# A change to a kernel

A Trainium2 kernel in raw Bass. Each change is traced through the code before it is run; then its result is given, and at the end why.

## The inputs

The reference program's inputs, by name, type and shape:

~~~text
x: float32 [8, 1024, 64]
adj: float32 [1024, 1024]
L0_gnn_H: float32 [1024, 64]
L0_gnn_W: float32 [64, 64]
L0_gnn_W_ind: float32 [64, 64]
L0_gnn_a_node: float32 [64]
L0_gnn_a_gn: float32 [64]
L0_gnn_a_ge: float32 [64]
L0_gnn_fcW: float32 [64, 128]
L0_gnn_fcb: float32 [128]
L0_gnn_av: float32 [128]
L1_gnn_Wh: float32 [8, 64, 128]
L1_gnn_bh: float32 [8, 128]
L1_gnn_W_out: float32 [1024, 64]
L1_gnn_b_out: float32 [64]
~~~

## The kernel

This version passes the check below. Parts that the changes do not touch are left out, as marked.

~~~python
from contextlib import ExitStack
import concourse.bass as bass
from concourse import mybir
FP32, FP16, BF16, I32 = mybir.dt.float32, mybir.dt.float16, mybir.dt.bfloat16, mybir.dt.int32
ALU, ACT, AX = mybir.AluOpType, mybir.ActivationFunctionType, mybir.AxisListType
RMAX = bass.bass_isa.ReduceOp.max
P = 128
B = 8
N = 1024
F = 64
T = N // P
BP = B // 2
BF = B * F
E = 64
HEADS = 8
HID = 128
HALF = 512
WCOL = 2 * P + 2
MASKED = -1e30
XS = 64.0
PSC = 16384.0
GTOP = 4.0
HTOP = 30000.0
EPS = 1e-5
FAST_SLOTS = 10
def residual_graph_layers(nc, a, out, stop=None):
    ctx = ExitStack()
    with ctx:
        sems = {}
        def s(name):
            if name not in sems:
                sems[name] = ctx.enter_context(nc.semaphore(name))
            return sems[name]
# ... lines 34 to 38 left out
        adj_mask = sb("adj_mask", [P, T, N], BF16)
        g_hi = sb("g_hi", [P, HEADS, P], FP16)
        g_lo = sb("g_lo", [P, HEADS, P], FP16)
        fold16 = sb("fold16", [P, P], FP16)
        fold = sb("fold", [P, P])
        h_unit = sb("h_unit", [P, 1])
        h_inv = sb("h_inv", [P, 1])
        h_scale = sb("h_scale", [P, 1])
        z_scale = sb("z_scale", [P, 1])
        g_scale = sb("g_scale", [P, HEADS])
        w_out = sb("w_out", [P, HEADS, P])
        bh = sb("bh", [P, HEADS])
# ... lines 51 to 55 left out
        proj = sb("proj", [P, T, BP, WCOL], c=L0)
        adjT = sb("adjT", [P, T, N], c=L0)
        x_t = sb("x_t", [P, BP, N], c=L0)
        industry = x_t[:].rearrange("p a (t q) -> p (a t) q", t=2)
        g_sum = adjT[:, 0:T // 2, :].rearrange("p a (t q) -> p (a t) q", t=2)
        tmp_a = sb("tmp_a", [P, 2, N], c=L0)
        tmp_b = sb("tmp_b", [P, 2, N], c=L0)
        tmp_c = sb("tmp_c", [P, 2, N], c=L0)
        tmp_d = sb("tmp_d", [P, 2, N], c=L0)
# ... lines 65 to 68 left out
        w_block = sb("w_block", [P, WCOL], c=L0)
        node_block = sb("node_block", [P, P], c=L0)
        w_all = sb("w_all", [P, HEADS, P], c=L0)
# ... lines 72 to 76 left out
        ones = sb("ones", [P, P], c=L0)
        g_abs = sb("g_abs", [P, HEADS], c=L0)
        w_norm = sb("w_norm", [P, HEADS], c=L0)
        b_abs = sb("b_abs", [P, HEADS], c=L0)
        h_top = sb("h_top", [P, F], c=L0)
        g_max = sb("g_max", [P, HEADS], c=L0)
        g_inv = sb("g_inv", [P, HEADS], c=L0)
        mask_t = sb("mask_t", [P, N], c=L0)
        edge_bias = sb("edge_bias", [P, N], BF16, c=L0)
        rank = sb("rank", [E, N], c=L0)
# ... lines 87 to 89 left out
        edge_max = sb("edge_max", [P, BP], c=L0)
        edge_sum = sb("edge_sum", [P, BP], c=L0)
        edge_inv = sb("edge_inv", [P, BP], c=L0)
        agg = sb("agg", [E, B, F], c=L0)
        agg_t = sb("agg_t", [F, BF], c=L0)
        he_r = sb("he_r", [F, BF], c=L0)
        he_e = sb("he_e", [F, BF], c=L0)
# ... lines 97 to 104 left out
        coef_sum = sb("coef_sum", [P, T, B], c=L0)
        sel = (mask_t[0:E, :], adjT[0:E, T - 1, :])
        max_all = sb("max_all", [P, 1], c=L0)
        max_one = sb("max_one", [P, 1], c=L0)
        max_count = sb("max_count", [1, 1], I32, c=L0)
        deg = sb("deg", [P, T], c=L0)
        av_row = sb("av_row", [P, 2, 31], c=L0)
        L0.close()
        ax = sb("ax", [P, B, N], FP16)
        x2 = sb("x2", [P, B, T, P], FP16)
        y_hi = sb("y_hi", [P, 2, N], FP16)
        y_lo = sb("y_lo", [P, 2, N], FP16)
        masked = sb("masked", [P, 2, N])
        probs = sb("probs", [P, 2, N])
        pt_hi = sb("pt_hi", [P, 2, T, HALF], FP16)
        pt_lo = sb("pt_lo", [P, 2, T, HALF], FP16)
# ... lines 121 to 124 left out
        osum = sb("osum", [P, 2, HALF])
        onorm = sb("onorm", [P, HALF])
        w2 = sb("w2", [P, P])
        zc = sb("zc", [P, 2, HALF])
        zm = sb("zm", [P, 2, HALF])
        cat = sb("cat", [P, HEADS, N])
        pt_sq = pt_hi[:].rearrange("p a m n -> p (a m n)").bitcast(FP32).rearrange("p (c f) -> p c f", f=F)
        ps = ctx.enter_context(nc.psum_tensor("ps", [P, 8, HALF], FP32))
        def h_of(t, lo=0, hi=BP):
            return proj[:, t, lo:hi, 0:P]
# ... lines 135 to 139 left out
        def pair_scores(pe, j):
            src, row = j // 16, j % 16
            pe.wait_ge(s("pair_tanh"), j + 1)
            nc.tensor.matmul(ps[0:16, 7, :], av_row[:, src, 15 - row:31 - row], tmp_c[:, j % 2, 0:HALF],
                             start=(j == 0), stop=(j == 31), skip_group_check=True).then_inc(s("pair_score"), 1)
        chained = [0]
        def link(ins):
            chained[0] += 1
            ins.then_inc(s("dve_chain"), 1)
            nc.vector.wait_ge(s("dve_chain"), chained[0])
        def layer_norm_dve(dve, tag, xs, sq):
            v = nc.vector
            link(v.tensor_reduce(ln_mean[:], xs, axis=AX.X, op=ALU.add))
            link(v.tensor_scalar(ln_mean[:], ln_mean[:], 1.0 / F, None, ALU.mult))
            v.tensor_tensor(xs, xs, ln_mean[:].unsqueeze(2).to_broadcast([P, T * B, F]), ALU.subtract).then_inc(s(tag + "centred"), 1)
            dve.wait_ge(s(tag + "square"), 1)
            link(v.tensor_reduce(ln_var[:], sq, axis=AX.X, op=ALU.add))
            v.tensor_scalar(ln_var[:], ln_var[:], 1.0 / F, EPS, ALU.mult, ALU.add).then_inc(s(tag + "var"), 1)
            dve.wait_ge(s(tag + "sqrt"), 1)
            link(v.reciprocal(ln_var[:], ln_var[:]))
        block = ctx.enter_context(nc.Block())
        @block.sync
        def _(sp):
            sp.dma_start(ident[:], a["consts"][:, 0:P]).then_inc(s("consts_in"), 16)
            sp.dma_start(tri[:], a["consts"][:, P:P + E]).then_inc(s("consts_in"), 16)
            sp.dma_start(slot_no[:], a["consts"][:, P + E:P + 2 * E]).then_inc(s("consts_in"), 16)
            for b in range(B):
                sp.dma_start(x_nat[:, :, b, :], a["x"][b].rearrange("(t p) f -> p t f", p=P)).then_inc(s("x_in"), 16)
            for half in range(2):
# ... lines 169 to 176 stand in the diff
                sp.dma_start(tmp_d[:, t % 2, :], a["adj"][t * P:t * P + P, :]).then_inc(s(f"adj_in{t % 2}"), 16)
            if stop != "x1":
                sp.wait_ge(s("x1_ready"), 2)
                for half in range(2):
                    sp.dma_start(w2[half * F:half * F + F, :], a["Wh"][0]).then_inc(s("w2_in"), 16)
                with sp.Fori(1, B * HEADS) as head:
                    sp.wait_ge(s("projected"), 2 * head + 1)
                    for half in range(2):
                        sp.dma_start(w2[half * F:half * F + F, :], a["Wh"][bass.ds(head % HEADS, 1)].rearrange("a f d -> (a f) d")).then_inc(s("w2_in"), 16)
                for q in range(4):
                    sp.wait_ge(s("ln1_out"), q + 1)
                    sp.dma_start(out[2 * q:2 * q + 2].rearrange("b (t p) f -> p b t f", p=P), x1[:, 2 * q:2 * q + 2]).then_inc(s("out_stored"), 16)
                sp.wait_ge(s("out_stored"), 64)
            if stop == "x1":
                sp.wait_ge(s("x1_ready"), 2)
                sp.wait_ge(s("wo_in"), 80)
                sp.dma_start(out.rearrange("b (t p) f -> p b t f", p=P), x1[:]).then_inc(s("out_stored"), 16)
                sp.wait_ge(s("out_stored"), 16)
        @block.scalar
        def _(act):
# ... lines 197 to 200 left out
            for half in range(2):
                r = slice(half * F, half * F + F)
                act.dma_start(w_block[r, half * F:half * F + F], a["W"]).then_inc(s("wb_in"), 16)
                act.dma_start(w_block[r, P + half * F:P + half * F + F], a["W_ind"]).then_inc(s("wb_in"), 16)
                act.dma_start(fc_w[r, :], a["fcW"]).then_inc(s("fc_in"), 16)
                act.dma_start(w_all[:, :, r], a["WhT"].rearrange("h d f -> d h f")).then_inc(s("wh_in"), 16)
                act.dma_start(w_out[:, :, r], a["W_out"].rearrange("(h d) f -> d h f", d=HID)).then_inc(s("wo_in"), 16)
            act.dma_start(fc_b[:], a["fcb"]).then_inc(s("fc_in"), 16)
            act.dma_start(av[:], a["av"]).then_inc(s("fc_in"), 16)
            act.dma_start(a_ge[:], a["a_ge"]).then_inc(s("fc_in"), 16)
# ... lines 211 to 216 stand in the diff
                    act.wait_ge(s("w_square"), h)
# ... lines 218 to 234 stand in the diff
                    act.wait_ge(s("edge_tr"), bp)
                act.activation(tmp_b[:, 0, :], tmp_a[:, 0, :], ACT.Exp, scale=-1.0, bias=edge_max[:, bp:bp + 1],
                               accum_out=edge_sum[:, bp:bp + 1]).then_inc(s("edge_exp"), 1)
                act.wait_ge(s("edge_tr"), bp + 1)
                if bp:
                    act.wait_ge(s("agg_made"), bp)
                act.activation(tmp_c[:, 0, :], ps[:, 6:8, :], ACT.Copy).then_inc(s("edge_tr_out"), 1)
            act.wait_ge(s("aggt_out"), 1)
            act.activation(he_r[:], agg_t[:], ACT.Relu).then_inc(s("he_re"), 1)
            act.activation(he_e[:], agg_t[:], ACT.Exp).then_inc(s("he_re"), 1)
            act.wait_ge(s("he_hid"), 1)
            act.wait_ge(s("fc_in"), 80)
            act.wait_ge(s("deg_sum"), T)
            act.activation(tmp_b[:, 1, 0:BF], ps[:, 5, :], ACT.Tanh, bias=fc_b[:]).then_inc(s("he_tanh"), 1)
            def pair(js):
                for j in js:
# ... lines 251 to 253 left out
                    act.activation(tmp_c[:, j % 2, 0:HALF], ps[:, 4 + j % 2, :], ACT.Tanh, bias=fc_b[:]).then_inc(s("pair_tanh"), 1)
            pair(range(16))
            def slots(tag, start, end):
# ... lines 257 to 266 left out
                def relu_exp(m, c):
                    act.wait_ge(s(tag + "z"), 4 * m + c + 1)
                    act.wait_ge(s(tag + "v"), 4 * m + c + 1)
                    act.activation(tmp_b[:, c % 2, :], tmp_a[:, c % 2, :], ACT.Relu).then_inc(s(tag + "relu"), 1)
                    act.activation(tmp_c[:, c % 2, :], tmp_a[:, c % 2, :], ACT.Exp).then_inc(s(tag + "exp"), 1)
# ... lines 272 to 301 left out
            act.activation(tmp_b[0:16, 0, 0:HALF], ps[0:16, 7, :], ACT.Tanh, scale=0.5).then_inc(s("pair_th"), 1)
            layer_norm_act(act, "ln0_", g_sum.rearrange("p t (b f) -> p (t b) f", b=B),
# ... lines 304 to 308 left out
            def exp(v, t):
# ... lines 310 to 313 left out
                act.activation(probs[:, t % 2, :], masked[:, t % 2, :], ACT.Exp, scale=-1.0, bias=neg_max[:, t % 2:t % 2 + 1],
                               accum_out=sums[:, t:t + 1]).then_inc(s("probs"), 1)
            def hi(v, t):
# ... lines 317 to 319 left out
                act.activation(pt_hi[:, t // 4, :, t % 4 * P:t % 4 * P + P],
                               ps[:, 2 + 2 * (t % 2):4 + 2 * (t % 2), :].rearrange("p a (m n) -> p (a m) n", n=P), ACT.Copy, scale=PSC).then_inc(s("hi"), 1)
            def take_sum(v, cc):
                act.wait_ge(s("pv"), 4 * (2 * v + cc) + 12)
                act.wait_ge(s("normed"), 2 * v + cc + 1)
                act.activation(osum[:, cc, :], ps[:, 6, :], ACT.Copy).then_inc(s("osum"), 1)
            def take_proj(v, cc, out_unit):
# ... lines 327 to 329 left out
                if out_unit:
                    act.activation(zc[:, cc, :], ps[:, 7, :], ACT.Identity, scale=z_scale[:], bias=b_out[:]).then_inc(s("z"), 1)
                else:
                    act.activation(zc[:, cc, :], ps[:, 7, :], ACT.Identity, scale=1.0 / (XS * PSC), bias=bh[:, bass.ds(v % HEADS, 1)]).then_inc(s("z"), 1)
            def take_y(v, cc):
# ... lines 335 to 338 left out
                act.activation(at(y_hi, v % 2, slice(cc * HALF, cc * HALF + HALF)), ps[:, 7, :], ACT.Copy).then_inc(s("y_hi"), 1)
            def take_h(q, cc):
                act.wait_ge(s("h_made"), 2 * q + cc + 3)
                act.nop(nofuse=True)
                act.activation(at(ax, q, slice(cc * HALF, cc * HALF + HALF)), ps[:, 7, :], ACT.Copy, scale=h_inv[:]).then_inc(s("h_hi"), 1)
# ... lines 344 to 373 left out
            for b in range(B):
                act.wait_ge(s("xt16"), b + 1)
                act.activation(ax[:, b, :], ps[:, b % 2, :].bitcast(FP16), ACT.Copy).then_inc(s("ax"), 1)
# ... lines 377 to 393 left out
            for b in range(B):
                act.wait_ge(s("h_t"), b + 1)
                act.activation(x2[:, b], ps[:, b % 2, :].bitcast(FP16), ACT.Copy).then_inc(s("h_x2"), 1)
# ... lines 397 to 399 left out
            exp(v0, 0)
            unit(v0, first=True, out_unit=True)
            with act.Fori(v0 + 1, v0 + B - 1) as v:
                unit(v, out_unit=True)
            unit(v0 + B - 1, last=True, out_unit=True)
            drain(v0 + B - 1, True)
            layer_norm_act(act, "ln1_", pt_sq, x1[:].rearrange("p b t f -> p (b t) f"))
        @block.tensor
        def _(pe):
            pe.wait_ge(s("w_in"), 48)
# ... lines 410 to 419 stand in the diff
                if q >= 4:
                    pe.wait_ge(s(f"xt_out{q % 2}"), (q - 4) // 2 + 1)
                for i in range(4):
                    t = (q % 2) * 4 + i
                    last = nc.tensor.transpose(ps[:, q % 4, i * P:i * P + P],
                                               x_nat[:, t, q // 2 * 2:q // 2 * 2 + 2, :].rearrange("p b f -> p (b f)"), ident[:])
                last.then_inc(s("xt_made"), 1)
            pe.wait_ge(s("xt_out0"), BP)
            pe.wait_ge(s("xt_out1"), BP)
            pe.wait_ge(s("w_ready"), 1)
            for i in range(T * BP):
                if i >= 4:
# ... lines 432 to 440 stand in the diff
                last = nc.tensor.matmul(ps[0:E, 6 + c, :], ones[0:E, 0:E], mask_t[0:E, c * HALF:c * HALF + HALF], start=True, stop=True)
            last.then_inc(s("cnt_made"), 1)
            pe.wait_ge(s("eff_made"), 1)
            for c in range(2):
                last = nc.tensor.matmul(ps[0:E, 6 + c, :], tri[0:E, :], tmp_a[0:E, 1, c * HALF:c * HALF + HALF], start=True, stop=True)
            last.then_inc(s("rank_made"), 1)
            pe.wait_ge(s("g_out"), 1)
# ... lines 448 to 453 stand in the diff
                for m in range(T):
                    last = nc.tensor.matmul(ps[:, 2 + t % 2, :], adjT[:, m, t * P:t * P + P], proj[:, m, :, P:2 * P], start=(m == 0), stop=(m == T - 1))
                last.then_inc(s("ind_made"), 1)
            for bp in range(BP):
                if bp:
                    pe.wait_ge(s("edge_lk"), bp)
                for c in range(2):
                    last = nc.tensor.matmul(ps[:, 4 + c, :], node_block[:], x_t[:, bp, c * HALF:c * HALF + HALF], start=True, stop=True)
                last.then_inc(s("edge_s"), 1)
                if bp == 0:
                    pe.wait_ge(s("adjT_in"), 16 * T)
                industry_sum(2 * bp)
                pe.wait_ge(s("edge_exp"), bp + 1)
                if bp:
                    pe.wait_ge(s("edge_tr_out"), bp)
                for t in range(T):
# ... lines 470 to 475 stand in the diff
                for t in range(T):
                    last = nc.tensor.matmul(ps[:, 0, bp * P:bp * P + P], tmp_c[:, 0, t * P:t * P + P], proj[:, t, bp, 0:P], start=(t == 0), stop=(t == T - 1))
                last.then_inc(s("agg_made"), 1)
            pe.wait_ge(s("agg_out"), 2 * BP)
            for b in range(B):
                last = nc.tensor.transpose(ps[0:F, 4, b * E:b * E + E], agg[:, b, :], ident[0:E, 0:E])
            last.then_inc(s("aggt_made"), 1)
            pe.wait_ge(s("he_made"), 1)
            pe.wait_ge(s("fc_in"), 80)
            nc.tensor.matmul(ps[:, 5, :], fc_w[0:F, :], he_r[:], start=True, stop=True).then_inc(s("he_hid"), 1)
            pe.wait_ge(s("he_tanh"), 1)
            for b in range(B):
                nc.tensor.matmul(ps[0:E, 7, b:b + 1], agg_t[:, b * E:b * E + E], a_ge[:], start=True, stop=True)
                nc.tensor.matmul(ps[0:E, 7, 8 + b:9 + b], tmp_b[:, 1, b * E:b * E + E], av[:], start=True, stop=True)
            pe.wait_ge(s("av_all_made"), 1)
            nc.tensor.matmul(ps[:, 6, :], av_all[:], tmp_b[:, 1, 0:BF], start=True, stop=True).then_inc(s("se_made"), 1)
# ... lines 492 to 494 left out
            def pair(q):
                src = (industry, g_sum)[q // 4]
                bp = q % 4
                if q >= 2:
                    pe.wait_ge(s("pair_t_out"), q - 1)
                for t in range(T):
                    last = nc.tensor.transpose(ps[:, 2 * (q % 2) + t // 4, t % 4 * P:t % 4 * P + P], src[:, t, bp * P:bp * P + P], ident[:])
# ... lines 502 to 505 left out
                for i in range(4):
# ... lines 507 to 511 left out
                    nc.tensor.matmul(ps[:, 4 + j % 2, :], fc_w[r, :], tmp_d[r, q % 2, c * HALF:c * HALF + HALF], start=True, stop=True).then_inc(s("pair_hid"), 1)
# ... lines 513 to 553 left out
                pe.wait_ge(s("max_count"), 1)
                many = pe.value_load(max_count[0:1, 0:1], min_val=0, max_val=E)
                with pe.If(many > start):
                    pe.wait_ge(s("f_g"), 4 * start + 2)
                    pe.wait_ge(s("f_csum"), start + 1)
                    slots("s_", start, end)
                    pe.wait_ge(s("s_g"), 4 * (end - start) + 2)
                    pe.wait_ge(s("s_csum"), end - start + 1)
            slots("f_", 0, FAST_SLOTS)
            rest(FAST_SLOTS, E)
# ... lines 564 to 571 stand in the diff
            for i in range(4):
                last = nc.tensor.transpose(ps[:, 6, i * 16:i * 16 + 16], tmp_b[0:16, 1, i * P:i * P + P], ident[0:16, 0:16])
            last.then_inc(s("pair_wgt_t"), 1)
            if stop == "x1":
                return
            def at(w, i, *rest):
                return w[(slice(None), i) + rest] if isinstance(i, int) else w[(slice(None), bass.ds(i, 1)) + rest].squeeze(1)
            def batch_of(v, out_unit):
                return v - B * HEADS if out_unit else v // HEADS
            def scores(v, t, out_unit):
# ... lines 582 to 584 left out
                for part, y in enumerate((y_hi, y_lo)):
                    for c in range(2):
                        last = nc.tensor.matmul(ps[:, c, :], at(y, v % 2, slice(t * P, t * P + P)),
                                                at(ax, batch_of(v, out_unit), slice(c * HALF, c * HALF + HALF)),
# ... lines 589 to 604 left out
            def repeat_inverse(v, cc):
                pe.wait_ge(s("rinv"), 2 * v + cc + 3)
                for i in range(4):
                    last = nc.tensor.transpose(ps[:, 7, i * P:i * P + P], rinv[:, 4 * cc + i:4 * cc + i + 1].to_broadcast([P, P]), ident[:])
# ... lines 609 to 614 left out
            def make_y(v, cc, out_unit):
                x_t_parts = at(ax, batch_of(v, out_unit), slice(cc * HALF, cc * HALF + HALF))
                if out_unit:
                    nc.tensor.matmul(ps[:, 7, :], fold16[:], x_t_parts, start=True, stop=True).then_inc(s("y"), 1)
                else:
                    nc.tensor.matmul(ps[:, 7, :], at(g_hi, v % HEADS, slice(0, P)), x_t_parts, start=True, stop=False)
                    nc.tensor.matmul(ps[:, 7, :], at(g_lo, v % HEADS, slice(0, P)), x_t_parts, start=False, stop=True).then_inc(s("y"), 1)
            def make_h(q, cc):
                pe.wait_ge(s("cat"), 2 * HEADS * q + 2 * HEADS + cc + 1)
                for h in range(HEADS):
                    last = nc.tensor.matmul(ps[:, 7, :], w_out[:, h, :], cat[:, h, cc * HALF:cc * HALF + HALF], start=(h == 0), stop=(h == HEADS - 1))
# ... lines 626 to 681 left out
            pe.wait_ge(s("wo_in"), 80)
# ... lines 683 to 739 left out
        def _(dve):
            v = nc.vector
            v.memset(w_block[:], 0.0).then_inc(s("w_block_zero"), 1)
            link(v.memset(node_block[:], 0.0))
            v.memset(ones[:], 1.0).then_inc(s("ones_made"), 1)
            dve.wait_ge(s("consts_in"), 48)
            v.tensor_copy(ident16[:], ident[:])
            for dup in range(2):
                v.tensor_tensor(fold[:, dup * F:dup * F + F], ident[:, 0:F], ident[:, F:P], ALU.add)
                v.tensor_tensor(fold16[:, dup * F:dup * F + F], ident[:, 0:F], ident[:, F:P], ALU.add)
            dve.wait_ge(s("wa_made"), 1)
            dve.wait_ge(s("w_block_zero"), 1)
            for half in range(2):
                r = slice(half * F, half * F + F)
                v.tensor_copy(w_block[r, 2 * P + half:2 * P + half + 1], ps[r, 4, 1:2])
                v.tensor_copy(node_block[r, half * F:half * F + F], ps[r, 4, 0:1].to_broadcast([F, F])).then_inc(s("wa_out"), 1)
            dve.wait_ge(s("wb_in"), 64)
            dve.wait_ge(s("wa_out"), 2)
            v.nop().then_inc(s("w_ready"), 1)
# ... lines 759 to 804 stand in the diff
            v.tensor_tensor(rank[:], ps[0:E, 6:8, :].rearrange("p a b -> p (a b)"), tmp_a[0:E, 1, :], ALU.mult).then_inc(s("rank_out"), 1)
            link(v.memset(max_all[:], 0.0))
            dve.wait_ge(s("rank_out"), 1)
            v.tensor_reduce(max_all[0:E, :], rank[:], axis=AX.X, op=ALU.max).then_inc(s("max_all"), 1)
            dve.wait_ge(s("hn_in"), 16)
            link(v.tensor_scalar(mask_n[:], mask_n[:], 0.0, None, ALU.is_gt))
            link(v.tensor_reduce(node_cnt[:], mask_n[:], axis=AX.X, op=ALU.add))
# ... lines 812 to 826 stand in the diff
                    dve.wait_ge(s("edge_exp"), bp)
                e_s = ps[:, 4:6, :].rearrange("p a b -> p (a b)")
                link(v.tensor_copy(tmp_a[:, 1, :], e_s))
                v.scalar_tensor_tensor(tmp_a[:, 1, :], e_s, 0.2, tmp_a[:, 1, :], ALU.mult, ALU.max).then_inc(s("edge_lk"), 1)
                dve.wait_ge(s("edge_lk"), bp + 1)
# ... lines 832 to 837 stand in the diff
                dve.wait_ge(s("agg_made"), bp + 1)
                for half in range(2):
                    r = slice(half * F, half * F + F)
                    v.tensor_scalar(agg[:, 2 * bp + half, :], ps[r, 0, bp * P + half * F:bp * P + half * F + F], edge_inv[r, bp:bp + 1], None, ALU.mult).then_inc(s("agg_out"), 1)
            dve.wait_ge(s("aggt_made"), 1)
            v.tensor_copy(agg_t[:], ps[0:F, 4, :]).then_inc(s("aggt_out"), 1)
            dve.wait_ge(s("he_re"), 2)
            link(v.scalar_tensor_tensor(he_r[:], he_e[:], 1.0, he_r[:], ALU.min, ALU.add))
            v.tensor_scalar(he_r[:], he_r[:], -1.0, None, ALU.add).then_inc(s("he_made"), 1)
            dve.wait_ge(s("fc_in"), 80)
            link(v.memset(av_row[:], 0.0))
            v.tensor_scalar(av_row[:, 0, 15:16], av[:], -1.0, None, ALU.mult).then_inc(s("av_row"), 1)
            v.tensor_copy(av_row[:, 1, 15:16], av[:]).then_inc(s("av_row"), 1)
            v.tensor_copy(av_all[:], av[:].to_broadcast([P, P])).then_inc(s("av_all_made"), 1)
# ... lines 852 to 854 left out
            dve.wait_ge(s("max_one"), 1)
            v.tensor_copy(max_count[:], max_one[0:1, :]).then_inc(s("max_count"), 1)
            v.tensor_scalar(av_all[:], ident[:], -1.0, None, ALU.mult).then_inc(s("neg_ident"), 1)
            def pair(q):
# ... lines 859 to 861 left out
                v.tensor_copy(tmp_d[:, q % 2, :], ps[:, 2 * (q % 2):2 * (q % 2) + 2, :].rearrange("p a b -> p (a b)")).then_inc(s("pair_t_out"), 1)
            se = ps[:, 6, :].rearrange("p (b e) -> p b e", b=B)
            tse = [tmp_a[:, i, 0:BF].rearrange("p (b e) -> p b e", b=B) for i in range(2)]
            for t in range(T):
                if t % 2 == 0:
                    pair(t // 2)
                link(v.tensor_tensor(tse[t % 2], se, mask_n[:, t, :].unsqueeze(1).to_broadcast([P, B, E]), ALU.add))
                link(v.tensor_reduce(se_max[:, t, :], tse[t % 2], axis=AX.X, op=ALU.max))
            def slots(tag, start, end):
# ... lines 871 to 874 left out
                def select(m, u):
# ... lines 876 to 879 left out
                    v.tensor_scalar(sel[u], rank[:], column, None, ALU.is_equal).then_inc(s(tag + "sel"), 1)
                def scores(m):
                    ex = ps[:, 4, 0:T * 17].rearrange("p (t c) -> p t c", t=T)
                    hn = proj[:, :, :, 2 * P:2 * P + 2]
                    dve.wait_ge(s(tag + "extra"), m + 1)
                    dve.wait_ge(s(tag + "th"), m + 1)
                    v.tensor_tensor(bl[:].rearrange("p t (a b) -> p t a b", a=BP), ex[:, :, 0:8].rearrange("p t (a b) -> p t a b", a=BP), hn, ALU.add).then_inc(s(tag + "bl"), 1)
                    dve.wait_ge(s(tag + "coef"), m + 1)
                    v.tensor_tensor(sx[:], ex[:, :, 8:16], se_max[:], ALU.subtract).then_inc(s(tag + "extra_read"), 1)
                    v.tensor_scalar(vb[:], ex[:, :, 16:17].rearrange("p t a -> p (t a)"), -MASKED, MASKED, ALU.mult, ALU.add).then_inc(s(tag + "extra_read"), 1)
                    dve.wait_ge(s(tag + "extra_read"), 2 * m + 3)
                    v.tensor_tensor(sx[:], sx[:], vb[:].unsqueeze(2).to_broadcast([P, T, B]), ALU.add).then_inc(s(tag + "sx"), 1)
                def weight(m, u):
# ... lines 893 to 895 left out
                    v.tensor_scalar(wgt[:, u], th[:], -0.5, 0.5, ALU.mult, ALU.add).then_inc(s(tag + "wgt"), 1)
                def blend(m, u, c):
# ... lines 898 to 901 left out
                    for i in range(2):
                        t = 2 * c + i
                        w3 = wgt[:, u, t, :].unsqueeze(2).to_broadcast([P, B, F])
                        last = v.tensor_tensor(tmp_a[:, c % 2, i * HALF:i * HALF + HALF].rearrange("p (b f) -> p b f", b=B),
                                               ps[:, 2 * (c % 2) + i, :].rearrange("p (b f) -> p b f", b=B), w3, ALU.mult)
                    last.then_inc(s(tag + "zw"), 1)
                    dve.wait_ge(s(tag + "zw"), j + 3)
                    zz = tmp_a[:, c % 2, :].rearrange("p (i a b) -> p i a b", i=2, a=BP)
                    v.tensor_tensor(zz, zz, proj[:, 2 * c:2 * c + 2, :, 0:P], ALU.add).then_inc(s(tag + "z"), 1)
                def elu(m, c):
# ... lines 912 to 914 left out
                    v.scalar_tensor_tensor(tmp_d[:, c % 2, :], tmp_c[:, c % 2, :], 1.0, tmp_b[:, c % 2, :], ALU.min, ALU.add).then_inc(s(tag + "v"), 1)
# ... lines 916 to 943 left out
                many = dve.value_load(max_count[0:1, 0:1], min_val=0, max_val=E)
                with dve.If(many > start):
                    dve.wait_ge(s("f_g"), 4 * start + 2)
                    dve.wait_ge(s("f_csum"), start + 1)
                    slots("s_", start, end)
                    dve.wait_ge(s("s_g"), 4 * (end - start) + 2)
                    dve.wait_ge(s("s_csum"), end - start + 1)
            slots("f_", 0, FAST_SLOTS)
            rest(FAST_SLOTS, E)
            dve.wait_ge(s("f_g"), 4 * FAST_SLOTS + 2)
# ... lines 954 to 965 stand in the diff
            dve.wait_ge(s("pair_wgt_t"), 1)
            link(v.tensor_copy(wgt[:, 0].rearrange("p (c i) b -> p c i b", c=2), ps[:, 6, 0:T * B].rearrange("p (i b c) -> p c i b", b=B, c=2)))
            link(v.tensor_tensor(g4, g4, wgt[:, 0].rearrange("p t b -> p (t b)").unsqueeze(2).to_broadcast([P, T * B, F]), ALU.mult))
            x4 = x_nat[:].rearrange("p t b f -> p (t b) f")
            link(v.tensor_tensor(i4, i4, x4, ALU.add))
            link(v.tensor_tensor(i4, i4, g4, ALU.add))
            layer_norm_dve(dve, "ln0_", i4, g4)
            for b2 in range(2):
                v.tensor_tensor(x1[:, 4 * b2:4 * b2 + 4, :, :].rearrange("p b t f -> p t b f") if False else x1[:, 4 * b2:4 * b2 + 4, :, :].transpose([0, 2, 1, 3]),
                                industry.rearrange("p t (b f) -> p t b f", b=B)[:, :, 4 * b2:4 * b2 + 4, :],
                                ln_var[:].rearrange("p (t b) -> p t b", b=B)[:, :, 4 * b2:4 * b2 + 4].unsqueeze(3).to_broadcast([P, T, 4, F]), ALU.mult).then_inc(s("x1_ready"), 1)
# ... lines 977 to 980 left out
            def mask(v, t):
# ... lines 982 to 984 left out
                nc.vector.tensor_tensor_reduce(out=masked[:, t % 2, :], in0=ps[:, 0:2, :].rearrange("p a b -> p (a b)"), in1=adj_mask[:, t, :], scale=cur_scale[:],
                                               scalar=3e38, op0=ALU.add, op1=ALU.min, accum_out=neg_max[:, t % 2:t % 2 + 1]).then_inc(s("masked"), 1)
            def lo(v, t):
                dve.wait_ge(s("hi"), 8 * v + t + 1)
                where = (slice(None), t // 4, slice(None), slice(t % 4 * P, t % 4 * P + P))
                nc.vector.scalar_tensor_tensor(pt_lo[where], ps[:, 2 + 2 * (t % 2):4 + 2 * (t % 2), :].rearrange("p a (m n) -> p (a m) n", n=P), PSC,
                                               pt_hi[where], ALU.mult, ALU.subtract).then_inc(s("lo"), 1)
            def invert(v, cc):
                dve.wait_ge(s("probs"), 8 * v + 4 * cc + 6)
                dve.wait_ge(s("rinv_rows"), 2 * v + cc + 1)
                nc.vector.reciprocal(rinv[:, 4 * cc:4 * cc + 4], sums[:, 4 * cc:4 * cc + 4]).then_inc(s("rinv"), 1)
            def normalise(v, cc):
# ... lines 997 to 999 left out
                nc.vector.tensor_tensor(onorm[:], osum[:, cc, :], ps[:, 7, :], ALU.mult).then_inc(s("normed"), 1)
            def take_y(v, cc):
                half = slice(cc * HALF, cc * HALF + HALF)
                dve.wait_ge(s("y_hi"), 2 * v + cc + 1)
                nc.vector.tensor_tensor(at(y_lo, v % 2, half), ps[:, 7, :], at(y_hi, v % 2, half), ALU.subtract).then_inc(s("y_out"), 1)
            def take_h(q, cc):
                dve.wait_ge(s("h_hi"), 2 * q + cc + 1)
                half = slice(cc * HALF, cc * HALF + HALF)
                low = ax[F:P, q, half] if isinstance(q, int) else ax[F:P, bass.ds(q, 1), half].squeeze(1)
                nc.vector.scalar_tensor_tensor(low, ps[F:P, 7, :], h_inv[F:P, :], low, ALU.mult, ALU.subtract).then_inc(s("h_lo"), 1)
            def unit(v, first=False, last=False, out_unit=False, h_batch=None):
                for t in range(T):
                    if t < 7:
                        mask(v, t + 1)
                    elif not last:
                        if not out_unit:
                            dve.wait_ge(s("masked"), 8 * v + 9)
                            nc.vector.tensor_copy(cur_scale[:], g_scale[:, bass.ds((v + 1) % HEADS, 1)]).then_inc(s("cur_scale"), 1)
# ... lines 1018 to 1047 left out
            for b in range(B):
                nc.vector.tensor_scalar(x2[:, b, :, 0:F], x1[:, b], XS, None, ALU.mult).then_inc(s("x2"), 1)
                dve.wait_ge(s("x2"), 2 * b + 1)
                nc.vector.scalar_tensor_tensor(x2[:, b, :, F:P], x1[:, b], XS, x2[:, b, :, 0:F], ALU.mult, ALU.subtract).then_inc(s("x2"), 1)
            nc.vector.tensor_copy(cur_scale[:], g_scale[:, 0:1]).then_inc(s("cur_scale"), 1)
# ... lines 1053 to 1072 left out
            nc.vector.tensor_copy(cur_scale[:], h_scale[:]).then_inc(s("cur_scale"), 1)
# ... lines 1074 to 1080 left out
            unit(v0 + B - 1, last=True, out_unit=True)
            drain(v0 + B - 1)
            for b in range(B):
                dve.wait_ge(s("zo"), b + 1)
                nc.vector.tensor_tensor(x1[:, b], x1[:, b], ps[:, b, :].rearrange("p (t f) -> p t f", f=F), ALU.add).then_inc(s("x1_done"), 1)
            dve.wait_ge(s("x1_done"), B)
            xf = x1[:].rearrange("p b t f -> p (b t) f")
            layer_norm_dve(dve, "ln1_", xf, pt_sq)
            for q in range(4):
                nc.vector.tensor_tensor(xf[:, 16 * q:16 * q + 16, :], xf[:, 16 * q:16 * q + 16, :], ln_var[:, 16 * q:16 * q + 16].unsqueeze(2).to_broadcast([P, 16, F]), ALU.mult).then_inc(s("ln1_out"), 1)
# ... lines 1091 to 1100 stand in the diff
            def slots(tag, start, end):
                pool.sem_inc(s(tag + "vc"), 5)
                if tag == "s_":
                    pool.sem_inc(s(tag + "g"), 2)
                    pool.sem_inc(s(tag + "csum"), 1)
                def slot(m, u):
                    pool.wait_ge(s(tag + "coef"), m + 2)
                    pool.wait_ge(s(tag + "csum"), m + 1)
                    g.tensor_tensor(coef_sum[:], coef_sum[:], coef[:, u], ALU.add).then_inc(s(tag + "csum"), 1)
                    for c in range(4):
                        j = m * 4 + c
                        vv = tmp_d[:, c % 2, :].rearrange("p (t f) -> p t f", f=F)
                        pool.wait_ge(s(tag + "v"), j + 3)
                        g.tensor_tensor(vv, vv, coef[:, u, 2 * c:2 * c + 2, :].rearrange("p t b -> p (t b)").unsqueeze(2).to_broadcast([P, 2 * B, F]), ALU.mult).then_inc(s(tag + "vc"), 1)
                        pool.wait_ge(s(tag + "vc"), j + 6)
                        pool.wait_ge(s(tag + "g"), j + 2)
                        gg = g_sum[:, 2 * c:2 * c + 2, :].rearrange("p t q -> p (t q)")
                        g.tensor_tensor(gg, gg, tmp_d[:, c % 2, :], ALU.add).then_inc(s(tag + "g"), 1)
# ... lines 1119 to 1134 left out
            def leaky(v, cc, slot):
                pool.wait_ge(s("z"), 2 * v + cc + 1)
                pool.nop(nofuse=True)
                g.tensor_scalar(zm[:, cc, :], zc[:, cc, :], 0.0, -0.99, ALU.min, ALU.mult).then_inc(s("zm"), 1)
                pool.wait_ge(s("zm"), 2 * v + cc + 1)
                where = cat[:, bass.ds(slot, 1), cc * HALF:cc * HALF + HALF].squeeze(1)
                g.tensor_tensor(where, zc[:, cc, :], zm[:, cc, :], ALU.add).then_inc(s("cat"), 1)
# ... lines 1142 to 1154 left out
def _layout(i):
# ... lines 1156 to 1160 left out
    consts[0:E, P:P + E] = np.triu(np.ones((E, E)))
    consts[:, P + E:P + 2 * E] = np.arange(1, E + 1)
    return {
        "consts": consts, "x": c(n["x"]), "adj": c(n["adj"]), "adjT": c(n["adj"].T),
# ... lines 1165 to 1170 left out
def kernel(**inputs):
# ... lines 1172 to 1176 left out
    out = nc.dram_tensor("out", (B, N, F), FP32, kind="ExternalOutput").ap()
# ... lines 1178 to 1180 left out
~~~

## The check

Each version is built for the chip and then run in the instruction-level simulator with its race detector on. The run must end, and the outputs must be finite and agree with the reference within bounds. A version can fail by a data race, a semaphore race, a deadlock, NaN or inf, wrong values, a read of memory that it has not written, or a refusal by the build. The simulator fills memory that was never written with NaN and refuses most reads of bytes that still belong to an earlier tile.

## Change 1, to the kernel above

~~~diff
--- before.py
+++ after.py
@@ -169,8 +169,6 @@
                 sp.dma_start(mask_t[half * E:half * E + E, :], a["HT"]).then_inc(s("ht_in"), 16)
             sp.dma_start(mask_n[:], a["H"].rearrange("(t p) e -> p t e", p=P)).then_inc(s("hn_in"), 16)
             for t in range(T):
-                sp.dma_start(adjT[:, t, :], a["adjT"][t * P:t * P + P, :]).then_inc(s("adjT_in"), 16)
-            for t in range(T):
                 if t >= 2:
                     sp.wait_ge(s("mask_made"), t - 1)
                     sp.wait_ge(s("deg_sum"), t - 1)
@@ -211,6 +209,20 @@
             act.dma_start(bh[:], a["bhT"]).then_inc(s("wo_in"), 16)
             for half in range(2):
                 act.dma_start(b_out[half * F:half * F + F, :], a["b_out"]).then_inc(s("wo_in"), 16)
+            for t in range(T):
+                act.dma_start(adjT[:, t, :], a["adjT"][t * P:t * P + P, :]).then_inc(s("adjT_in"), 16)
+            for q in range(1, 2 * BP, 2):
+                act.wait_ge(s("xt_made"), q + 1)
+                act.activation(x_t[:, q // 2, HALF:N], ps[:, q % 4, :], ACT.Copy).then_inc(s("xt_out1"), 1)
+            for i in range(1, T * BP, 2):
+                if i % 4 == 1:
+                    t = i // 4
+                    act.wait_ge(s(f"adj_in{t % 2}"), 16 * (t // 2 + 1))
+                    if t:
+                        act.wait_ge(s("deg_sum"), t)
+                    act.activation(tmp_b[:, 1, :], tmp_d[:, t % 2, :], ACT.Copy, accum_out=deg[:, t:t + 1]).then_inc(s("deg_sum"), 1)
+                act.wait_ge(s("proj_made"), i + 1)
+                act.activation(proj[:, i // BP, i % BP, :], ps[:, i % 4, 0:WCOL], ACT.Copy).then_inc(s("proj_out1"), 1)
             act.wait_ge(s("wh_in"), 32)
             for h in range(HEADS):
                 if h:
@@ -218,17 +230,6 @@
                 act.activation(tmp_b[:, 0, 0:F], w_all[:, h, 0:F], ACT.Square, accum_out=w_norm[:, h:h + 1]).then_inc(s("w_square"), 1)
             act.wait_ge(s("w_square"), HEADS)
             act.activation(w_norm[:], w_norm[:], ACT.Sqrt).then_inc(s("w_norm"), 1)
-            for q in range(1, 2 * BP, 2):
-                act.wait_ge(s("xt_made"), q + 1)
-                act.activation(x_t[:, q // 2, HALF:N], ps[:, q % 4, :], ACT.Copy).then_inc(s("xt_out1"), 1)
-            for i in range(1, T * BP, 2):
-                act.wait_ge(s("proj_made"), i + 1)
-                act.activation(proj[:, i // BP, i % BP, :], ps[:, i % 4, 0:WCOL], ACT.Copy).then_inc(s("proj_out1"), 1)
-            for t in range(T):
-                act.wait_ge(s(f"adj_in{t % 2}"), 16 * (t // 2 + 1))
-                if t:
-                    act.wait_ge(s("deg_sum"), t)
-                act.activation(tmp_b[:, 1, :], tmp_d[:, t % 2, :], ACT.Copy, accum_out=deg[:, t:t + 1]).then_inc(s("deg_sum"), 1)
             for bp in range(BP):
                 act.wait_ge(s("edge_masked"), bp + 1)
                 if bp:
@@ -410,10 +411,6 @@
             pe.wait_ge(s("consts_in"), 48)
             nc.tensor.matmul(ps[0:F, 4, 0:2], w_t[:], w_cols[:], start=True, stop=True)
             nc.tensor.matmul(ps[F:P, 4, 0:2], w_t[:], w_cols[:], start=True, stop=True).then_inc(s("wa_made"), 1)
-            pe.wait_ge(s("wh_in"), 32)
-            for h in range(HEADS):
-                last = nc.tensor.matmul(ps[:, 5, h * F:h * F + F], w_all[:, h, :], w_all[:, h, 0:F], start=True, stop=True)
-            last.then_inc(s("g_made"), 1)
             pe.wait_ge(s("x_in"), 16 * B)
             pe.wait_ge(s("ones_made"), 1)
             for q in range(2 * BP):
@@ -432,9 +429,6 @@
                     pe.wait_ge(s(f"proj_out{i % 2}"), (i - 4) // 2 + 1)
                 nc.tensor.matmul(ps[:, i % 4, 0:WCOL], x_t[:, i % BP, i // BP * P:i // BP * P + P], w_block[:],
                                  start=True, stop=True).then_inc(s("proj_made"), 1)
-            pe.wait_ge(s("w_abs"), 1)
-            nc.tensor.matmul(ps[:, 6, :], ones[:], tmp_c[:, 0, 0:HALF], start=True, stop=True).then_inc(s("h_bound"), 1)
-            pe.wait_ge(s("h_top"), 1)
             pe.wait_ge(s("mask_t_made"), 1)
             pe.wait_ge(s("ones_made"), 1)
             for c in range(2):
@@ -448,6 +442,10 @@
             pe.wait_ge(s("rank_out"), 1)
             pe.wait_ge(s("proj_out0"), T * BP // 2)
             pe.wait_ge(s("proj_out1"), T * BP // 2)
+            pe.wait_ge(s("wh_in"), 32)
+            for h in range(HEADS):
+                last = nc.tensor.matmul(ps[:, 1, h * F:h * F + F], w_all[:, h, :], w_all[:, h, 0:F], start=True, stop=True)
+            last.then_inc(s("g_made"), 1)
             def industry_sum(t):
                 if t >= 2:
                     pe.wait_ge(s("ind_out"), t - 1)
@@ -470,6 +468,10 @@
                     last = nc.tensor.transpose(ps[:, 6 + t // 4, t % 4 * P:t % 4 * P + P], tmp_b[:, 0, t * P:t * P + P], ident[:])
                 last.then_inc(s("edge_tr"), 1)
                 industry_sum(2 * bp + 1)
+                if bp == 0:
+                    pe.wait_ge(s("w_abs"), 1)
+                    pe.wait_ge(s("g_out"), 2)
+                    nc.tensor.matmul(ps[:, 1, :], ones[:], tmp_c[:, 1, 0:HALF], start=True, stop=True).then_inc(s("h_bound"), 1)
                 pe.wait_ge(s("edge_tr_out"), bp + 1)
                 if bp:
                     pe.wait_ge(s("agg_out"), 2 * bp)
@@ -564,8 +566,8 @@
             pe.wait_ge(s("f_zw"), 4 * FAST_SLOTS + 2)
             pe.wait_ge(s("f_extra_read"), 2 * FAST_SLOTS + 1)
             pe.wait_ge(s("f_th"), FAST_SLOTS + 1)
-            pe.wait_ge(s("g_final"), 1)
             for q in range(4, 8):
+                pe.wait_ge(s("g_final"), q - 3)
                 pair(q)
             pair_scores(pe, 31)
             pe.wait_ge(s("pair_wgt"), 1)
@@ -759,46 +761,18 @@
             for q in range(0, 2 * BP, 2):
                 dve.wait_ge(s("xt_made"), q + 1)
                 v.tensor_copy(x_t[:, q // 2, 0:HALF], ps[:, q % 4, :]).then_inc(s("xt_out0"), 1)
-            dve.wait_ge(s("g_made"), 1)
-            gp = ps[:, 5, :].rearrange("p (h f) -> p h f", h=HEADS)
-            v.tensor_reduce(g_abs[:], gp, axis=AX.X, op=ALU.max, apply_absolute_value=True).then_inc(s("g_abs"), 1)
-            dve.wait_ge(s("g_max"), 1)
-            v.tensor_scalar(g_max[:], g_max[:], 1.0 / GTOP, 1e-30, ALU.mult, ALU.max).then_inc(s("g_max"), 1)
-            dve.wait_ge(s("g_max"), 2)
-            link(v.reciprocal(g_inv[:], g_max[:]))
-            v.tensor_scalar(g_scale[:], g_max[:], -1.0 / (XS * XS), None, ALU.mult)
-            for dup in range(2):
-                link(v.tensor_tensor(g_hi[:, :, dup * F:dup * F + F], gp, g_inv[:].unsqueeze(2).to_broadcast([P, HEADS, F]), ALU.mult))
-            gs = tmp_a[:, 0, 0:BF].rearrange("p (h f) -> p h f", h=HEADS)
-            link(v.tensor_tensor(gs, gp, g_inv[:].unsqueeze(2).to_broadcast([P, HEADS, F]), ALU.mult))
-            for dup in range(2):
-                v.tensor_tensor(g_lo[:, :, dup * F:dup * F + F], gs, g_hi[:, :, 0:F], ALU.subtract).then_inc(s("g_out"), 1)
-            dve.wait_ge(s("w_norm"), 1)
-            dve.wait_ge(s("wo_in"), 80)
-            link(v.tensor_scalar(b_abs[:], bh[:], -1.0, None, ALU.mult))
-            link(v.tensor_tensor(b_abs[:], b_abs[:], bh[:], ALU.max))
-            link(v.scalar_tensor_tensor(w_norm[:], w_norm[:], float(F) ** 0.5, b_abs[:], ALU.mult, ALU.add))
-            wa = tmp_c[:, 0, 0:HALF].rearrange("p (h f) -> p h f", h=HEADS)
-            link(v.tensor_scalar(wa, w_out[:, :, 0:F], -1.0, None, ALU.mult))
-            link(v.tensor_tensor(wa, wa, w_out[:, :, 0:F], ALU.max))
-            v.tensor_tensor(wa, wa, w_norm[:].unsqueeze(2).to_broadcast([P, HEADS, F]), ALU.mult).then_inc(s("w_abs"), 1)
             for i in range(0, T * BP, 2):
+                if i % 4 == 0:
+                    t = i // 4
+                    dve.wait_ge(s(f"adj_in{t % 2}"), 16 * (t // 2 + 1))
+                    v.tensor_scalar(adj_mask[:, t, :], tmp_d[:, t % 2, :], 0.0, MASKED, ALU.is_equal, ALU.mult).then_inc(s("mask_made"), 1)
                 dve.wait_ge(s("proj_made"), i + 1)
                 v.tensor_copy(proj[:, i // BP, i % BP, :], ps[:, i % 4, 0:WCOL]).then_inc(s("proj_out0"), 1)
-            dve.wait_ge(s("h_bound"), 1)
-            v.tensor_reduce(h_top[:], ps[:, 6, :].rearrange("p (h f) -> p f h", h=HEADS), axis=AX.X, op=ALU.add).then_inc(s("h_top"), 1)
-            dve.wait_ge(s("h_top"), 1)
-            link(v.tensor_reduce(h_unit[:], h_top[:], axis=AX.X, op=ALU.max))
-            link(v.tensor_scalar(h_unit[:], h_unit[:], 1.0 / HTOP, 1e-15, ALU.mult, ALU.max))
-            v.reciprocal(h_inv[:], h_unit[:])
-            v.tensor_scalar(h_scale[:], h_unit[:], h_unit[:], -1.0, ALU.mult, ALU.mult)
-            link(v.tensor_scalar(z_scale[:], h_unit[:], 1.0 / PSC, None, ALU.mult))
             dve.wait_ge(s("ht_in"), 32)
             v.tensor_scalar(mask_t[:], mask_t[:], 0.0, None, ALU.is_gt).then_inc(s("mask_t_made"), 1)
             dve.wait_ge(s("mask_t_made"), 1)
             link(v.tensor_scalar(edge_bias[:], mask_t[:], -MASKED, MASKED, ALU.mult, ALU.add))
             dve.wait_ge(s("cnt_made"), 1)
-            dve.wait_ge(s("g_out"), 2)
             v.scalar_tensor_tensor(tmp_a[0:E, 1, :], ps[0:E, 6:8, :].rearrange("p a b -> p (a b)"), 0.0, mask_t[0:E, :], ALU.is_equal, ALU.add).then_inc(s("eff_made"), 1)
             dve.wait_ge(s("rank_made"), 1)
             dve.wait_ge(s("eff_made"), 1)
@@ -812,15 +786,45 @@
             link(v.tensor_scalar(node_empty[:], node_cnt[:], 0.0, None, ALU.is_equal))
             link(v.tensor_tensor(mask_n[:], mask_n[:], node_empty[:].unsqueeze(2).to_broadcast([P, T, E]), ALU.add))
             link(v.tensor_scalar(mask_n[:], mask_n[:], -MASKED, MASKED, ALU.mult, ALU.add))
-            for t in range(T):
-                dve.wait_ge(s(f"adj_in{t % 2}"), 16 * (t // 2 + 1))
-                v.tensor_scalar(adj_mask[:, t, :], tmp_d[:, t % 2, :], 0.0, MASKED, ALU.is_equal, ALU.mult).then_inc(s("mask_made"), 1)
             dve.wait_ge(s("deg_sum"), T)
             link(v.tensor_scalar(deg[:], deg[:], 1.0, None, ALU.max))
             link(v.reciprocal(deg[:], deg[:]))
             def industry_mean(t):
                 dve.wait_ge(s("ind_made"), t + 1)
                 v.tensor_scalar(industry[:, t, :], ps[:, 2 + t % 2, :], deg[:, t:t + 1], None, ALU.mult).then_inc(s("ind_out"), 1)
+            def scale_g():
+                dve.wait_ge(s("g_made"), 1)
+                gp = ps[:, 1, :].rearrange("p (h f) -> p h f", h=HEADS)
+                v.tensor_reduce(g_abs[:], gp, axis=AX.X, op=ALU.max, apply_absolute_value=True).then_inc(s("g_abs"), 1)
+                dve.wait_ge(s("g_max"), 1)
+                v.tensor_scalar(g_max[:], g_max[:], 1.0 / GTOP, 1e-30, ALU.mult, ALU.max).then_inc(s("g_max"), 1)
+                dve.wait_ge(s("g_max"), 2)
+                link(v.reciprocal(g_inv[:], g_max[:]))
+                v.tensor_scalar(g_scale[:], g_max[:], -1.0 / (XS * XS), None, ALU.mult)
+                for dup in range(2):
+                    link(v.tensor_tensor(g_hi[:, :, dup * F:dup * F + F], gp, g_inv[:].unsqueeze(2).to_broadcast([P, HEADS, F]), ALU.mult))
+                gs = tmp_d[:, 0, 0:BF].rearrange("p (h f) -> p h f", h=HEADS)
+                link(v.tensor_tensor(gs, gp, g_inv[:].unsqueeze(2).to_broadcast([P, HEADS, F]), ALU.mult))
+                for dup in range(2):
+                    v.tensor_tensor(g_lo[:, :, dup * F:dup * F + F], gs, g_hi[:, :, 0:F], ALU.subtract).then_inc(s("g_out"), 1)
+                dve.wait_ge(s("w_norm"), 1)
+                dve.wait_ge(s("wo_in"), 80)
+                link(v.tensor_scalar(b_abs[:], bh[:], -1.0, None, ALU.mult))
+                link(v.tensor_tensor(b_abs[:], b_abs[:], bh[:], ALU.max))
+                link(v.scalar_tensor_tensor(w_norm[:], w_norm[:], float(F) ** 0.5, b_abs[:], ALU.mult, ALU.add))
+                wa = tmp_c[:, 1, 0:HALF].rearrange("p (h f) -> p h f", h=HEADS)
+                link(v.tensor_scalar(wa, w_out[:, :, 0:F], -1.0, None, ALU.mult))
+                link(v.tensor_tensor(wa, wa, w_out[:, :, 0:F], ALU.max))
+                v.tensor_tensor(wa, wa, w_norm[:].unsqueeze(2).to_broadcast([P, HEADS, F]), ALU.mult).then_inc(s("w_abs"), 1)
+            def scale_h():
+                dve.wait_ge(s("h_bound"), 1)
+                v.tensor_reduce(h_top[:], ps[:, 1, :].rearrange("p (h f) -> p f h", h=HEADS), axis=AX.X, op=ALU.add).then_inc(s("h_top"), 1)
+                dve.wait_ge(s("h_top"), 1)
+                link(v.tensor_reduce(h_unit[:], h_top[:], axis=AX.X, op=ALU.max))
+                link(v.tensor_scalar(h_unit[:], h_unit[:], 1.0 / HTOP, 1e-15, ALU.mult, ALU.max))
+                v.reciprocal(h_inv[:], h_unit[:])
+                v.tensor_scalar(h_scale[:], h_unit[:], h_unit[:], -1.0, ALU.mult, ALU.mult)
+                link(v.tensor_scalar(z_scale[:], h_unit[:], 1.0 / PSC, None, ALU.mult))
             for bp in range(BP):
                 dve.wait_ge(s("edge_s"), bp + 1)
                 if bp:
@@ -832,6 +836,10 @@
                 v.tensor_tensor_reduce(out=tmp_a[:, 0, :], in0=tmp_a[:, 1, :], in1=edge_bias[:], scale=-1.0, scalar=3e38,
                                        op0=ALU.add, op1=ALU.min, accum_out=edge_max[:, bp:bp + 1]).then_inc(s("edge_masked"), 1)
                 industry_mean(2 * bp)
+                if bp == 0:
+                    scale_g()
+                if bp == 1:
+                    scale_h()
                 dve.wait_ge(s("edge_exp"), bp + 1)
                 link(v.reciprocal(edge_inv[:, bp:bp + 1], edge_sum[:, bp:bp + 1]))
                 industry_mean(2 * bp + 1)
@@ -954,12 +962,17 @@
             dve.wait_ge(s("f_csum"), FAST_SLOTS + 1)
             link(v.reciprocal(coef_sum[:], coef_sum[:]))
             g4 = g_sum.rearrange("p t (b f) -> p (t b) f", b=B)
-            link(v.tensor_tensor(g4, g4, coef_sum[:].rearrange("p t b -> p (t b)").unsqueeze(2).to_broadcast([P, T * B, F]), ALU.mult))
-            v.tensor_scalar(g_sum, g_sum, -1.0, None, ALU.add).then_inc(s("g_final"), 1)
+            def g_mean(bp):
+                gb = g_sum[:, :, bp * P:bp * P + P].rearrange("p t (b f) -> p t b f", b=2)
+                link(v.tensor_tensor(gb, gb, coef_sum[:, :, 2 * bp:2 * bp + 2].unsqueeze(3).to_broadcast([P, T, 2, F]), ALU.mult))
+                v.tensor_scalar(gb, gb, -1.0, None, ALU.add).then_inc(s("g_final"), 1)
+            g_mean(0)
             for q in range(4, 8):
+                if q < 7:
+                    g_mean(q - 3)
                 pair(q)
             i4 = industry.rearrange("p t (b f) -> p (t b) f", b=B)
-            dve.wait_ge(s("g_final"), 1)
+            dve.wait_ge(s("g_final"), BP)
             link(v.tensor_tensor(g4, g4, i4, ALU.subtract))
             dve.wait_ge(s("pair_th"), 1)
             v.tensor_scalar(tmp_b[0:16, 1, 0:HALF], tmp_b[0:16, 0, 0:HALF], 0.5, 0.5, ALU.mult, ALU.add).then_inc(s("pair_wgt"), 1)
@@ -1091,10 +1104,10 @@
         @block.gpsimd
         def _(pool):
             g = nc.gpsimd
+            pool.wait_ge(s("max_all"), 1)
+            g.partition_all_reduce(max_one[:], max_all[:], P, RMAX).then_inc(s("max_one"), 1)
             pool.wait_ge(s("g_abs"), 1)
             g.partition_all_reduce(g_max[:], g_abs[:], P, RMAX).then_inc(s("g_max"), 1)
-            pool.wait_ge(s("max_all"), 1)
-            g.partition_all_reduce(max_one[:], max_all[:], P, RMAX).then_inc(s("max_one"), 1)
             pool.wait_ge(s("ind_made"), T)
             g.memset(g_sum, 0.0).then_inc(s("f_g"), 2)
             g.memset(coef_sum[:], 0.0).then_inc(s("f_csum"), 1)
~~~

### Trace

1. Hunks in order.
 - SP: the eight adjT loads leave the queue.
 - ACT: issues those loads (adjT_in), then the x_t odd copies and proj odd copies. The deg sums are interleaved (tmp_b[:,1], tmp_d, deg_sum), and w_square/w_norm comes last.
 - PE: the g matmuls leave bank 5 and h_bound leaves bank 6. g_made now follows the proj_out waits in bank 1; h_bound in bank 1 follows industry_sum(1) at bp 0, reading tmp_c[:,1].
 - PE tail: g_final is counted 1 to 4 per q.
 - DVE: the mask writes move into the proj loop, the g/h scaling becomes scale_g (bp 0, scratch tmp_d[:,0]) and scale_h (bp 1), the wait on g_out 2 before eff is gone, and g_mean is per pair.
 - Pool: max_one comes before g_max.

2. ACT and SP start. Can the interleaved adjacency loop lock? SP load t waits for mask_made and deg_sum at t-1, so slot t%2 has been read for t-2.
 - DVE i=0 gives t=0 and ACT i=1 gives t=0, with adj_in0 at 16.
 - Middle: i=16/17 gives t=4, which needs adj_in0 at 48. SP load 4 needs mask_made 3 and deg_sum 3, raised at i=8/9.
 - Last: i=28/29 gives t=7, which needs adj_in1 at 64. Load 7 needs counts of 6, raised at i=20/21.

 PE proj i waits for proj_out{i%2} at (i-4)//2+1. For i=20 that is 9, met by even copies 0..16. None of this depends on anything later, so the loop runs.

3. The loads behind adjT_in. Each increments by 16, and the only printed wait is the full `pe.wait_ge(s("adjT_in"), 16 * T)` = 128. The Trainium skill says only the full count shows that all data has landed, and this wait is for that full count. adjT slots are distinct, so the loads do not overlap one another.

4. tmp_b on ACT. deg writes tmp_b[:,1,:], w_square writes tmp_b[:,0,0:F]: disjoint. Each deg pass waits for deg_sum t, and w_square waits for its own count. Closed by `act.wait_ge(s("w_square"), HADS)` in meaning; the printed name there is HEADS.

5. Removed blocks and their waits on PE. Signals moved: g_made, g_out, w_abs, h_bound, h_top. h_top's PE wait is removed along with its block, but g_out has a wait in unchanged text. After rank_made the kernel prints `last.then_inc(s("rank_made"), 1)` followed by `pe.wait_ge(s("g_out"), 1)`. Does the diff delete it?
 - The hunk `-432,9 +429,6` covers old lines 432 to 440. Old 441 is the cnt matmul, 442 cnt_made, 443 the eff_made wait, 444 and 445 the tri loop, 446 rank_made, 447 the g_out wait.
 - The next hunk is `-448,6 +442,10`, starting at the rank_out wait.
 - The offset after the first is -6 (two removed earlier on SP, fourteen added and eleven removed... the stated starts already carry the sum: 432 becomes 429, then three lines go). Old 441 maps to 435 and old 447 to 441, just before new 442.

 So the line stays, at new line 441, between two hunks.

6. Who raises g_out in the new version? The printed increments are the two in scale_g:
 `v.tensor_tensor(g_lo[...], gs, g_hi[:, :, 0:F], ALU.subtract).then_inc(s("g_out"), 1)`.
 scale_g begins with `dve.wait_ge(s("g_made"), 1)`. g_made is raised by PE after the eight bank-1 matmuls. Those come in PE program order after:
 - `pe.wait_ge(s("g_out"), 1)` (new 441)
 - `pe.wait_ge(s("rank_out"), 1)`
 - proj_out0 and proj_out1 at 16
 - `pe.wait_ge(s("wh_in"), 32)`

 PE stands at g_out 0 and never issues the g matmuls. A second cycle closes as well: scale_g is called inside bp 0 after `dve.wait_ge(s("edge_s"), bp + 1)`, and edge_s comes from PE later than the same wait.

7. Could another engine raise g_out first? In the old code the DVE block before the proj loop did, with bank 5 and g_made already issued, so the old wait was met. The left-out lines cannot be read. The printed count `pe.wait_ge(s("g_out"), 2)` before h_bound matches exactly the two dup passes, which is evidence against an extra increment, since the g_hi/g_lo writers are all printed.

8. Does anything fail before PE reaches that wait?
 - Bank 6 and 7 cnt: h_bound no longer writes bank 6, so the first writes there come after mask_t_made.
 - eff writes tmp_a[:,1], and the old g scratch tmp_a[:,0] is gone, so dropping the g_out wait there leaves no hazard.
 - rank: `dve.wait_ge(s("rank_made"), 1)` and eff_made precede the multiply, and rank_out follows.
 - The x_t and proj banks q%4 and i%4 keep their xt_out and proj_out waits.

 No conflict appears in this prefix. DVE goes on through max_all, mask_n and deg, then parks on edge_s. Pool runs max_one, then parks on g_abs. ACT parks on edge_masked after w_norm.

9. Remaining places, reached only if PE went on.
 - Bank 1 is free after proj_out1 at 16, and h_bound waits for g_out 2, after the last gp read.
 - tmp_d[:,0] is free after deg_sum T. tmp_c[:,1] is read before agg_made.
 - scale_h precedes agg_out of bp 1, which orders the later bank-1 writes of pair.
 - g_final: the g_mean calls give counts 1 to 4, PE waits for q-3, and DVE's BP is 4.

 These look consistent.

10. Correction to step 5: the bracketed tally there is not needed; the two hunk headers alone fix new line 441. Correction to step 4: the wait is on HEADS, and it closes the w_square write.

11. Weighing. The retained `pe.wait_ge(s("g_out"), 1)` sits ahead of the only g_made producer, and g_out depends on g_made. This is met on every schedule, and no earlier fault was found in the executed prefix. The forecast is a hang with PE, DVE, ACT and Pool all waiting.

Verdict before the run: it deadlocks (chance of passing: 3 in 100).

### Result

The version deadlocked.

~~~text
DeadlockException: Deadlock detected!
simulate(): machine quiescent with 21 timeline(s) still parked — deadlock:
  core 0 I-1960: parked on SemWait { wait: SyncWait { sync_type: semaphore, id: 200, ant_name: Some("g_out"), wait_mode: sem_ge_imm, wait_value: Some(1), wait_reg: None }, receive_overhead_ns: 12 }
  core 0 I-230: parked on SemWait { wait: SyncWait { sync_type: semaphore, id: 126, ant_name: Some("edge_masked"), wait_mode: sem_ge_imm, wait_value: Some(1), wait_reg: None }, receive_overhead_ns: 8 }
  core 0 I-6007: parked on SemWait { wait: SyncWait { sync_type: semaphore, id: 203, ant_name: Some("edge_s"), wait_mode: sem_ge_imm, wait_value: Some(1), wait_reg: None }, receive_overhead_ns: 7 }
[cut]
~~~

## Trying a fix

Steps 5 to 7 found this. I-1960 is PE on g_out (id 200) at 1; I-6007 is DVE on edge_s at 1, I-230 ACT on edge_masked at 1; the rest is cut. Moving g_made below the old bank-5 guard set it off. That guard must go; h_bound's g_out 2 guards bank 1.

~~~diff
--- before.py
+++ after.py
@@ -439,5 +439,4 @@
                 last = nc.tensor.matmul(ps[0:E, 6 + c, :], tri[0:E, :], tmp_a[0:E, 1, c * HALF:c * HALF + HALF], start=True, stop=True)
             last.then_inc(s("rank_made"), 1)
-            pe.wait_ge(s("g_out"), 1)
             pe.wait_ge(s("rank_out"), 1)
             pe.wait_ge(s("proj_out0"), T * BP // 2)
~~~

PE can now issue g_made and edge_s, so DVE reaches scale_g and raises g_out and w_abs before h_bound needs them. Bank 5 holds no g data, and bank 1 is rewritten only after g_out reaches 2. The scratch in tmp_d[:,0] and tmp_c[:,1] looks free. The remaining risk is a hidden race in the unexecuted tail, such as the split g_final or left-out lines; it seems small. Chance of passing: 88 in 100.

The patched version passed the check.

The run confirms that the deadlock is gone and that no race or wrong value shows in the tail that had not run before; the patched version was not run on a chip. The patch cures the fault: it takes one wait out of PE's queue, adds no order and keeps every move of the change. The split `g_final` passed only together with the rest.

## Why change 1 failed

The rule comes from the code: a wait cannot be met when the increments it needs depend on an instruction that stands after it on its own queue. Before the change PE issued the bank-5 matmuls near its start, and DVE raised `g_out` before its projection copies, so the same wait was harmless. A chip would hang as well, since the Trainium skill lists an unsatisfiable set of semaphore waits as a cause of hangs; not run.

The trace in hindsight. The forecast was right, by the real cause. Step 5 decided it by establishing from the hunk ranges that the old wait survives between two hunks; step 6 then closed both cycles.

Step 4 is false in "HADS": the printed name is `HEADS`; step 10 corrects it. Step 5's bracketed tally leaves out four PE lines removed before that hunk, while its offset of -6 is right; step 10 sets the tally aside.

Step 7 rested partly on left-out lines when it leaned against another raiser of `g_out`; the message bears it out, as the semaphore never reached 1. The parks on `edge_s` and `edge_masked` bear out step 8 for DVE and ACT; the Pool park is not in the uncut text. The pass of the patched version supports step 9's closures.

To carry over. When a producer is moved later on an engine's queue, look for every unchanged wait on what it leads to, including waits between the diff's hunks, and check that none whose count needs the producer now stands ahead of it on that queue.
